# A change to a kernel

A Trainium2 kernel in raw Bass. Each change is traced through the code before it is run; then its result is given, and at the end why.

## The kernel

This version passes the check below. Parts that the changes do not touch are left out, as marked.

~~~python
from contextlib import ExitStack
import concourse.bass as bass
from concourse import mybir
F32 = mybir.dt.float32
BF16 = mybir.dt.bfloat16
I16 = mybir.dt.int16
I32 = mybir.dt.int32
ALU = mybir.AluOpType
ACT = mybir.ActivationFunctionType
AX = mybir.AxisListType
DVE_ONLY = [mybir.EngineType.DVE]
P = 128
H = 64
D = 128
D64 = 64
EPS = 1e-5
WIN = 64
RUNS = (13, 6, 4, 3)
PARTS = (1, 2, 3, 4)
CH = 128
UNITS = 13
GN = 4
GW = GN * P
FIRST_W = 2 * P
UPPER_AT = FIRST_W + 4 * GW + WIN
SUMS = UPPER_AT + 4 * GW + WIN
SLOTS = 5
X_SEMS = 8
DENSE = 15
LEAD_IN = 6
START_CLEAR = 512
APART = 2
ZONES = (0, 3, 1, 2)
def counts_of(c):
    if c == CH - 1:
        return [(0, 0, P), (1, 1, P)], [(6, 0, 2, H)]
    if c < 32:
        return [(0, 0, P), (1, 0, P)], [(12, 0, 0, P)]
    if c < 64:
        return [(0, 0, P), (1, 1, P)], []
    if c < 96:
        return [(0, 0, P), (1, 1, P), (0, 2, P), (1, 2, P)], []
    return [(0, 0, P), (1, 1, P), (0, 2, P), (1, 3, P)], []
def run_of(c):
    return RUNS[c // 32]
def first_edge(c):
    return c * 13 * P if c <= 32 else 32 * 13 * P + (c - 32) * 12 * P
def batches_of(c):
    q = c // 32
    if c == CH - 1:
        return [(0, 3, P, 0), (3, 3, P, 1), (6, 1, H, 0)]
    kinds = ((2,), (0, 1), (0, 1, 2), (0, 1, 0, 1))[q]
    return [(b * RUNS[q], RUNS[q], P, kinds[b]) for b in range(PARTS[q])]
def build_gnn(nc, x, dst, edge_attr_128, edge_attr_64, W_self, W_neigh, W_edge, W_final, b_final,
              W1, b1, W2, b2, out):
    N = x.shape[0]
    E = dst.shape[0]
    LAST_E = E - first_edge(CH - 1)
    assert LAST_E == 2 * 3 * P + H
    NT = -(-N // P)
    LAST_N = N - (NT - 1) * P
    ORDER, SIDE = [], []
# ... lines 63 to 72 left out
    SPLIT = low
    ORDER += range(DENSE)
    SIDE += ["dense"] * DENSE
    AT = {c: t for t, c in enumerate(ORDER)}
    NG = 1 + -(-(N - FIRST_W) // GW)
    def begin_of(g):
        return FIRST_W + (g - 1) * GW if g else 0
    def end_of(g):
        return min(N, begin_of(g + 1))
    def tiles_of(g):
        return -(-(end_of(g) - begin_of(g)) // P)
    def tile_of(g):
        return begin_of(g) // P
    def place(edge, sign):
        s = edge / E
        return N * s * s + sign * (11 * N * s * (s * (1 - s) / E) ** 0.5 + 12)
    reach = []
    for c, side in zip(ORDER, SIDE):
        lo, hi = place(first_edge(c), -1), place(first_edge(c + 1) if c < CH - 1 else E, 1) + WIN
        reach.append([0] if side == "dense" else [g for g in range(NG) if lo < end_of(g) and hi >= begin_of(g)])
    READY = [max(t for t in range(CH) if g in reach[t]) + 1 for g in range(NG)]
    SEQ = sorted(range(NG), key=lambda g: READY[g])
    TAKE = []
    for g in SEQ:
        TAKE.append(max(READY[g], TAKE[-1] + APART if TAKE else 0))
    TURN = {g: q for q, g in enumerate(SEQ)}
    LOWER = sorted({g for t in range(CH) if SIDE[t] != "top" for g in reach[t]})
    UPPER = sorted({g for t in range(CH) if SIDE[t] == "top" for g in reach[t]})
    BOTH = [g for g in LOWER if g in UPPER]
    FOLDS = [(q, a) for q, g in enumerate(SEQ) if g % 4 == 1
             for a in ([FIRST_W] if g > 1 and g in LOWER else []) + ([UPPER_AT] if g in UPPER else [])]
    def columns_of(g):
        at = [(0 if g == 0 else FIRST_W + (g - 1) % 4 * GW)] if g in LOWER else []
        return at + ([UPPER_AT + (g - 1) % 4 * GW] if g in UPPER else [])
    CLEARS = [(1, UPPER_AT + 3 * GW, UPPER_AT + 4 * GW + WIN), (1, UPPER_AT, UPPER_AT + GW), (2, START_CLEAR, FIRST_W + GW),
              (3, UPPER_AT + 2 * GW, UPPER_AT + 3 * GW), (4, UPPER_AT + GW, UPPER_AT + 2 * GW), (5, FIRST_W + GW, FIRST_W + 2 * GW),
              (6, FIRST_W + 2 * GW, FIRST_W + 3 * GW), (7, FIRST_W + 3 * GW, FIRST_W + 4 * GW + WIN)]
    for q, g in enumerate(SEQ):
        for at, other in ((FIRST_W, g + 4 if g and g in LOWER else 0), (UPPER_AT, g - 4 if g in UPPER else 0)):
# ... lines 112 to 115 left out
    def cleared(t):
        return sum(1 for k, _, _ in CLEARS if k + 2 <= t)
    def bounds(t):
        if SIDE[t] == "dense":
            return 0, FIRST_W
        done = CLEARS[:cleared(t)]
        free = {g for g in range(NG) if TAKE[TURN[g]] > t}
        if SIDE[t] == "bottom":
            lo = min(g for g in free if g) if 1 not in free else 0
            hi = lo
            while hi + 1 in LOWER and hi + 1 in free and (hi < 4 or TAKE[TURN[hi - 3]] + 11 <= t):
                hi += 1
            end = begin_of(hi + 1)
            for k, a, b in CLEARS[:8]:
                if k + 2 > t and a < UPPER_AT:
                    end = min(end, a)
            return begin_of(lo), end
        hi = max(free)
        lo = hi
        while lo - 1 in UPPER and lo - 1 in free and (lo - 1 > NG - 5 or TAKE[TURN[lo + 3]] + 11 <= t):
            lo -= 1
        return begin_of(lo), N + WIN if hi == NG - 1 else begin_of(hi + 1)
    for t in range(CH):
        lo, hi = bounds(t)
        assert SIDE[t] == "dense" or lo <= max(0, place(first_edge(ORDER[t]), -1)), (t, ORDER[t], lo, hi)
        assert hi >= min(N, place(first_edge(ORDER[t] + 1) if ORDER[t] < CH - 1 else E, 1)) + (0 if SIDE[t] == "dense" else WIN), (t, ORDER[t], lo, hi)
        assert SIDE[t] != "top" or t >= 6
    def changes(k):
        values = [bounds(AT[c])[k] for c in range(CH)]
        return [(c, values[c] - (values[c - 1] if c else 0)) for c in range(CH) if c == 0 or values[c] != values[c - 1]]
    STEPS = [changes(0), changes(1)]
    N_STEPS = max(len(s) for s in STEPS)
    SELF = []
    for q in range(NG - 1, -1, -1):
        t = min(TAKE[q] - 9, SELF[0] - 2 if SELF else CH)
        while any(t + 4 == r + 6 or t + 6 == r + 10 for r in TAKE):
            t -= 1
        SELF.insert(0, t)
    assert SELF[0] >= 0, SELF
    TICKS = CH + 13
    def x_done(q):
        return sum(32 if SEQ[k] == NG - 1 else 16 for k in range(q % X_SEMS, q + 1, X_SEMS))
    HOT_SUMS, ADDED, LOADED, in_slot = [0], [0], [], [0] * SLOTS
    for t, c in enumerate(ORDER):
        HOT_SUMS.append(HOT_SUMS[-1] + (2 if c >= 96 else 3))
        ADDED.append(ADDED[-1] + len(batches_of(c)))
        in_slot[t % SLOTS] += 64 if c == CH - 1 else 32
        LOADED.append(in_slot[t % SLOTS])
    tp_use, row_use = {}, {}
    for t in range(TICKS):
        for q in range(NG):
            if t == TAKE[q] + 6:
                tp_use["n", q] = len(tp_use)
            if t == TAKE[q] + 10:
                row_use["n", q] = len(row_use)
        for q in range(NG):
            if t == SELF[q] + 4:
                tp_use["s", q] = len(tp_use)
            if t == SELF[q] + 6:
                row_use["s", q] = len(row_use)
    assert len(tp_use) == len(row_use) == 2 * NG
    HOTS = 4
    AHEAD = 3
    BANKS = 3
    X_LEAD = 6
    WARM_UP = 5
    N_CONST = 10
    COPIED_AT = (1, 2, 3)
    GP, GR = 125, 16
    GC = E // (GP * GR)
    assert GC * GP * GR == E
    PASSES = GW // WIN
    GG = -(-N // GW)
    GEN_LAST = NT - (GG - 1) * GN
    with ExitStack() as ctx:
        def sb(name, shape, dt=F32):
            return ctx.enter_context(nc.sbuf_tensor(name, shape, dt))
        def sem(name):
            return ctx.enter_context(nc.semaphore(name))
        agg = sb("agg", [P, 3, SUMS])
        x0 = sb("x0", [P, NT, D])
        ring128 = sb("ring128", [P, SLOTS, UNITS, D])
        ring64 = sb("ring64", [P, SLOTS, UNITS, D64])
# ... lines 199 to 204 left out
        base_pair = base[0:1, :, :].rearrange("p c b -> p (c b)").bitcast(I32)
        hn = sb("hn", [P, GN, D])
        hT = sb("hT", [P, GW])
        own = sb("own", [P, GN, D])
        h2 = sb("h2", [P, GN, D])
        h2T = sb("h2T", [P, GW])
        hid = sb("hid", [P, GW])
        w_a = sb("w_a", [P, D])
        w_c = sb("w_c", [P, 2, D + 1])
        w1a = sb("w1a", [P, D])
        w1b = sb("w1b", [P, D])
        w2 = sb("w2", [P, D])
        b0_bc = sb("b0_bc", [P, D])
# ... lines 218 to 231 left out
        gen = sb("gen", [1, 1], I32)
        bn = sb("bn", [P, GN, 6])
        mv1 = sb("mv1", [P, 2, GN, 2])
        std1 = sb("std1", [P, 2, GN])
        rstd1 = sb("rstd1", [P, 2, GN])
        nmr1 = sb("nmr1", [P, 2, GN])
        bn2 = sb("bn2", [P, GN, 6])
        mv2 = sb("mv2", [P, 2, GN, 2])
        std2 = sb("std2", [P, 2, GN])
        rstd2 = sb("rstd2", [P, 2, GN])
        nmr2 = sb("nmr2", [P, 2, GN])
        deg = sb("deg", [P, GN])
        rdeg = sb("rdeg", [P, GN])
        SCRATCH = (3, 8)
        flat = x0[:, :, :].rearrange("p t f -> p (t f)")
        at = [begin_of(SCRATCH[0])]
        def scratch(cols):
            at[0] += cols
            assert at[0] <= end_of(SCRATCH[1])
            return flat[:, at[0] - cols:at[0]]
        rel_f = scratch(UNITS * P)
        dst_i = rel_f.bitcast(I32)
# ... lines 254 to 257 left out
        ps = ctx.enter_context(nc.psum_tensor("ps", [P, 8, 512], F32))
        BANK_NB, BANK_TP, BANK_ROW, BANK_HID = 3, 5, 6, 7
        ps_nb = ps[:, BANK_NB:BANK_NB + 2, 0:2 * (D + 1)].rearrange("p b (t c) -> p b t c", t=2)
        ps_tp, ps_row, ps_hid = ps[:, BANK_TP, :], ps[:, BANK_ROW, :], ps[:, BANK_HID, :]
        ps_base = ps[0:1, BANK_HID, :]
        ps_viol = ps[:, BANK_HID, 256:257]
        def ps_tab(q):
            return ps[:, BANK_NB + q, 0:UNITS * 32].rearrange("p (u c) -> p u c", u=UNITS)
        s_const, s_dve, s_passed = sem("s_const"), sem("s_dve"), sem("s_passed")
        s_dst_clear, s_dst0, s_dst, s_firsts, s_rel, s_tab, s_untab, s_base = (
# ... lines 268 to 270 left out
        s_load = [sem(f"s_load{i}") for i in range(SLOTS)]
        s_x = [sem(f"s_xin{i}") for i in range(X_SEMS)]
        s_xpad, s_hot, s_hotsum, s_mm, s_added, s_zero = (
            sem(n) for n in ("s_xpad", "s_hot", "s_hotsum", "s_mm", "s_added", "s_zero"))
        s_bn1, s_mv1, s_std1, s_rstd1, s_nmr1, s_hn, s_xb = (
            sem(n) for n in ("s_bn1", "s_mv1", "s_std1", "s_rstd1", "s_nmr1", "s_hn", "s_xb"))
        s_tp, s_tpc, s_row, s_rowc, s_self = (sem(n) for n in ("s_tp", "s_tpc", "s_row", "s_rowc", "s_self"))
        s_fold, s_nb, s_deg, s_x1, s_bn2, s_mv2, s_std2, s_rstd2, s_nmr2 = (
            sem(n) for n in ("s_fold", "s_nb", "s_deg", "s_x1", "s_bn2", "s_mv2", "s_std2", "s_rstd2", "s_nmr2"))
        s_h2, s_x1b, s_hid, s_hr, s_store = (sem(n) for n in ("s_h2", "s_x1b", "s_hid", "s_hr", "s_store"))
        s_gdst, s_gtab, s_gload, s_ghot, s_gmm, s_gev, s_gx, s_gstep, s_gst = (
            sem(n) for n in ("s_gdst", "s_gtab", "s_gload", "s_ghot", "s_gmm", "s_gev", "s_gx", "s_gstep", "s_gst"))
        GSTEPS = 16
# ... lines 284 to 289 left out
        def otherwise(eng, general):
            eng.wait_ge(s_gen, 1)
            again = eng.value_load(gen[0:1, 0:1], min_val=0, max_val=1)
            with eng.If(again > 0):
                general()
        def every_group(eng, group):
            with eng.Fori(0, GG - 1) as g:
                group(g)
            group(GG - 1)
        def apart(eng):
            eng.sem_inc(s_passed, 1)
        @block.sync
        def _(sp):
            sp.wait_ge(s_dst_clear, 1)
            z0 = 32 * UNITS * P
            sp.dma_start(dst_i[0:32, :], dst[0:z0].rearrange("(r e) -> r e", r=32)).then_inc(s_dst0, 16)
            def load_edges(t):
                c = ORDER[t]
                slot, e0, R = t % SLOTS, first_edge(c), run_of(c)
                if t >= SLOTS:
                    sp.wait_ge(s_mm, t - SLOTS + 1)
                nb = 2 if c == CH - 1 else PARTS[c // 32]
                e1 = e0 + nb * R * P
                for ring, feats in ((ring128, edge_attr_128), (ring64, edge_attr_64)):
                    sp.dma_start(ring[:, slot, 0:nb * R, :].rearrange("p (b r) f -> p b (r f)", b=nb),
                                 feats[e0:e1, :].rearrange("(b p r) f -> p b (r f)", p=P, r=R)).then_inc(s_load[slot], 16)
                    if c == CH - 1:
                        sp.dma_start(ring[0:H, slot, 6, :], feats[e1:E, :]).then_inc(s_load[slot], 16)
            load_edges(0)
            for r0, r1, e0, w in ((96, 126, first_edge(96), 12 * P), (126, 127, first_edge(126), 12 * P),
                                  (127, 128, first_edge(127), LAST_E), (32, 96, z0, 12 * P)):
                sp.dma_start(dst_i[r0:r1, 0:w], dst[e0:e0 + (r1 - r0) * w].rearrange("(r e) -> r e", e=w)).then_inc(s_dst, 16)
            rest = 12 * P - LAST_E
            sp.dma_start(dst_i[127:128, LAST_E:12 * P], dst[E - rest:E].rearrange("(r e) -> r e", r=1)).then_inc(s_dst, 16)
            for t in range(1, CH):
                load_edges(t)
            sp.wait_ge(s_store, 16 * (NG + 1))
            def general():
                sp.dma_start(gen_dst_i, dst.rearrange("(p e) -> p e", p=GP)).then_inc(s_gdst, 16)
                def group(g):
                    with sp.Fori(0, PASSES) as w:
                        with sp.Fori(0, GC) as c:
                            sp.wait_ge(s_gmm, (g * PASSES + w) * GC + c + 1)
                            for ring, feats in ((gen_r128, edge_attr_128), (gen_r64, edge_attr_64)):
                                sp.dma_start(ring, feats.rearrange("(p c r) f -> p c (r f)", p=GP, r=GR)[
                                    :, bass.ds(c, 1), :].rearrange("p o f -> p (o f)")).then_inc(s_gload, 16)
                    sp.wait_ge(s_gst, g * 32 + 32)
                    if not isinstance(g, int):
                        rows = x[bass.ds(g * GW, GW), :].rearrange("(j p) f -> p j f", p=P)
                        sp.dma_start(x0[:, 0:2, :], rows[:, 0:2, :]).then_inc(s_gx, 16)
                        sp.dma_start(x0[:, 2:4, :], rows[:, 2:4, :]).then_inc(s_gx, 16)
                        sp.wait_ge(s_gstep, g * GSTEPS + GSTEPS + 1)
                        rows = out[bass.ds(g * GW, GW), :].rearrange("(j p) f -> p j f", p=P)
                        sp.dma_start(rows[:, 0:2, :], x0[:, 0:2, :]).then_inc(s_gst, 16)
                        sp.dma_start(rows[:, 2:4, :], x0[:, 2:4, :]).then_inc(s_gst, 16)
                    else:
                        n0 = g * GW
                        sp.dma_start(x0[:, 0, :], x[n0:n0 + P, :]).then_inc(s_gx, 16)
                        sp.dma_start(x0[0:LAST_N, 1, :], x[n0 + P:N, :]).then_inc(s_gx, 16)
                        sp.wait_ge(s_gstep, g * GSTEPS + GSTEPS + 1)
                        sp.dma_start(out[n0:n0 + P, :], x0[:, 0, :]).then_inc(s_gst, 16)
                        sp.dma_start(out[n0 + P:N, :], x0[0:LAST_N, 1, :]).then_inc(s_gst, 16)
                        sp.wait_ge(s_gst, g * 32 + 64)
                every_group(sp, group)
            otherwise(sp, general)
        @block.gpsimd
        def _(pool):
            own_const = [0]
            def const(ins):
                own_const[0] += 1
                ins.then_inc(s_const, 1)
                pool.wait_ge(s_const, own_const[0])
            const(nc.gpsimd.memset(ident[:], 0.0))
            const(nc.gpsimd.affine_select(out=ident[:], in_=ident[:], compare_op=ALU.not_equal, fill=1.0, base=0,
                                          pattern=[[-1, P]], channel_multiplier=1))
            const(nc.gpsimd.iota(iota_win[:], pattern=[[1, WIN]], base=0, channel_multiplier=0,
                                 allow_small_or_imprecise_dtypes=True))
            const(nc.gpsimd.memset(ones_f[:], 1.0))
            const(nc.gpsimd.memset(ones_h[:], 1.0))
            const(nc.gpsimd.iota(chunk_no[:], pattern=[[0, 1]], base=0, channel_multiplier=1,
                                 allow_small_or_imprecise_dtypes=True))
            const(nc.gpsimd.memset(eps[:], EPS))
            const(nc.gpsimd.memset(w_c[:, :, :], 0.0))
            const(nc.gpsimd.memset(w_c[0:1, 0, D:D + 1], 1.0))
            const(nc.gpsimd.memset(w_c[H:H + 1, 1, D:D + 1], 1.0))
            assert own_const[0] == N_CONST
            nc.gpsimd.memset(x0[:, NT - 1, :], 0.0).then_inc(s_xpad, 1)
            def steps_of(k):
                made = STEPS[k]
                nc.gpsimd.memset(step_by[:, k, :], float(GW)).then_inc(s_steps, 1)
                pool.wait_ge(s_steps, 2 * k + 1)
                for i, (c, by) in enumerate(made):
                    last = nc.gpsimd.memset(steps[:, k, i:i + 1], float(c))
                    if by != GW:
                        last = nc.gpsimd.memset(step_by[:, k, i:i + 1], float(by))
                if len(made) < N_STEPS:
                    last = nc.gpsimd.memset(steps[:, k, len(made):N_STEPS], float(CH))
                last.then_inc(s_steps, 1)
            def add_b0(q):
                nt, j0 = tiles_of(SEQ[q]), tile_of(SEQ[q])
                pool.wait_ge(s_hn, q + 1)
                if q == 0:
                    pool.wait_ge(s_w, 160)
                rows = x0[:, j0:j0 + nt, :]
                nc.gpsimd.tensor_tensor(rows, rows, b0_bc[:, :].unsqueeze(1).to_broadcast([P, nt, D]), ALU.add).then_inc(s_xb, 1)
            def add_self(q):
                nt, j0 = tiles_of(SEQ[q]), tile_of(SEQ[q])
                pool.wait_ge(s_xb, q + 1)
                pool.wait_ge(s_rowc, row_use["s", q] + 1)
                rows = x0[:, j0:j0 + nt, :]
                nc.gpsimd.tensor_tensor(rows, rows, own[:, 0:nt, :], ALU.add).then_inc(s_self, 1)
            def add_b2(q):
                nt, j0 = tiles_of(SEQ[q]), tile_of(SEQ[q])
                pool.wait_ge(s_h2, q + 1)
                rows = x0[:, j0:j0 + nt, :]
                nc.gpsimd.tensor_tensor(rows, rows, b2_bc[:, :].unsqueeze(1).to_broadcast([P, nt, D]), ALU.add).then_inc(s_x1b, 1)
            def clear(k, a, b):
                done = [q for q in range(NG) if TAKE[q] + 9 == k]
                if done:
                    pool.wait_ge(s_hid, done[-1] + 1)
                else:
                    pool.wait_ge(s_mm, k)
                nc.gpsimd.memset(agg[:, :, a:b], 0.0).then_inc(s_zero, 1)
            def hot_sums(at):
                c = ORDER[at]
# ... lines 415 to 420 left out
                def add(out, a, b):
                    count[0] += 1
                    nc.gpsimd.tensor_tensor(out, a, b, ALU.add).then_inc(s_hotsum, 1)
                    return count[0]
                if c == CH - 1:
                    b = h[:, 0:6, :].rearrange("p (b r) n -> p b r n", r=3)
# ... lines 427 to 468 left out
        def _(pe):
            def warm_up():
                for i in range(WARM_UP):
                    nc.tensor.matmul(ps[:, 2, 0:P], ones_f[:], ident[:], start=True, stop=True)
            def table(q):
                pe.wait_ge(s_rel, ZONES.index(q) + 1)
                rows = rel_f[32 * q:32 * q + 32, :]
                R = RUNS[q]
                for u in range(R * PARTS[q]):
                    e0 = u // R * R * P
                    last = nc.tensor.transpose(ps_tab(q)[:, u, :], rows[:, e0:e0 + R * P].rearrange("c (p r) -> c r p", r=R)[:, u % R, :],
                                               ident[32 * q:32 * q + 32, 32 * q:32 * q + 32])
                if q == 3:
                    last = nc.tensor.transpose(ps_tab(q)[0:H, 12, :], rows[:, 6 * P:6 * P + H], ident[96:128, 96:128])
                last.then_inc(s_tab, 1)
            def bases():
                pe.wait_ge(s_firsts, 1)
                for b in range(4):
                    last = nc.tensor.matmul(ps_base[:, b * CH:(b + 1) * CH], firsts[:, b:b + 1], ident[:], start=True, stop=True)
                last.then_inc(s_psbase, 1)
            def weights(k):
                if k == 0:
                    pe.wait_ge(s_w, 160)
                    pe.wait_ge(s_base, 1)
                    for h in range(2):
                        last = nc.tensor.transpose(ps_hid[:, h * P:(h + 1) * P], wf_raw[:, h * P:(h + 1) * P], ident[:])
                    last.then_inc(s_wps, 1)
                elif k == 1:
                    pe.wait_ge(s_wsb, 1)
                    nc.tensor.matmul(ps_hid[:, 0:D], ws_raw, wfT[:, 0, :], start=True, stop=True)
                    nc.tensor.matmul(ps_hid[:, D:2 * D], wn_raw, wfT[:, 1, :], start=True, stop=True).then_inc(s_wps, 1)
                else:
                    pe.wait_ge(s_wsb, 2)
                    nc.tensor.matmul(ps_hid[H:P, 0:D], we_raw, t1, start=True, stop=True)
                    nc.tensor.matmul(ps_hid[0:H, D:2 * D], we_raw, t1, start=True, stop=True).then_inc(s_wps, 1)
            def verdict():
                pe.wait_ge(s_viol, 1)
                pe.wait_ge(s_wsb, 3)
                nc.tensor.matmul(ps_viol, ones_f[:], nviol[:], start=True, stop=True).then_inc(s_psviol, 1)
            def sums(t):
# ... lines 509 to 517 left out
                for i, (u0, R, K, kind) in enumerate(batches_of(c)):
# ... lines 519 to 530 left out
                    o += 3 * WIN if kind == 2 else 2 * WIN
                assert o <= 512
                while upper or lower:
                    here = []
# ... lines 535 to 538 left out
                    for (u, K, o), feats in here:
                        nc.tensor.matmul(bank[feats, o:o + WIN], ring64[0:K, slot, u, :], onehot[0:K, hot, u, :],
                                         start=False, stop=True, skip_group_check=True)
                sums_of_hots, single = counts_of(c)
                halves = onehot[:, hot, :, :].bitcast(BF16).rearrange("p u (n h) -> p u n h", h=2)
                for u, h, i, K in single:
                    nc.tensor.matmul(bank[h * H:h * H + H, places[i][h]:places[i][h] + WIN], ones_h[0:K, :], halves[0:K, u, :, 1],
                                     start=False, stop=True, skip_group_check=True)
                pe.wait_ge(s_hotsum, HOT_SUMS[t + 1])
                for k, (h, i, K) in enumerate(sums_of_hots):
                    last = nc.tensor.matmul(bank[h * H:h * H + H, places[i][h]:places[i][h] + WIN], ones_h[0:K, :], hot_sum[0:K, hot, k, :],
                                            start=False, stop=True, skip_group_check=True)
                last.then_inc(s_mm, 1)
            def turn(key, rows, ready):
                q = key[1]
                pe.wait_ge(ready, q + 1)
                pe.wait_ge(s_untab, 4)
                if tp_use[key]:
                    pe.wait_ge(s_tpc, tp_use[key])
                for j in range(tiles_of(SEQ[q])):
                    last = nc.tensor.transpose(ps_tp[:, j * P:(j + 1) * P], rows[:, j, :], ident[:])
                last.then_inc(s_tp, 1)
            def own_part(q):
                pe.wait_ge(s_tpc, tp_use["s", q] + 1)
                pe.wait_ge(s_wsb, 3)
                if row_use["s", q]:
                    pe.wait_ge(s_rowc, row_use["s", q])
                for j in range(tiles_of(SEQ[q])):
                    last = nc.tensor.matmul(ps_row[:, j * D:(j + 1) * D], hT[:, j * P:(j + 1) * P], w_a[:], start=True, stop=True)
                last.then_inc(s_row, 1)
            def neigh(q):
                g = SEQ[q]
                pe.wait_ge(s_added, ADDED[min(CH, TAKE[q])])
                for i, (k, _) in enumerate(FOLDS):
                    if k == q:
                        pe.wait_ge(s_fold, 2 * i + 2)
                if q:
                    pe.wait_ge(s_x1, q)
                else:
                    pe.wait_ge(s_untab, 4)
                parts = [(a, k) for a in columns_of(g) for k in range(2)]
                for j in range(tiles_of(g)):
                    for i, (a, k) in enumerate(parts):
                        last = nc.tensor.matmul(ps_nb[:, j // 2, j % 2, :], agg[:, 1 + k, a + j * P:a + (j + 1) * P], w_c[:, k, :],
                                                start=i == 0, stop=i == len(parts) - 1)
                last.then_inc(s_nb, 1)
            def hidden(q):
                g = SEQ[q]
                w = tiles_of(g) * P
                if q:
                    pe.wait_ge(s_hr, q)
                else:
                    pe.wait_ge(s_gen, 1)
                for i, a in enumerate(columns_of(g)):
                    nc.tensor.matmul(ps_hid[:, 0:w], w1b[:], agg[:, 0, a:a + w], start=i == 0, stop=False)
                pe.wait_ge(s_tpc, tp_use["n", q] + 1)
                nc.tensor.matmul(ps_hid[:, 0:w], w1a[:], h2T[:, 0:w], start=False, stop=True).then_inc(s_hid, 1)
            def output(q):
                pe.wait_ge(s_hr, q + 1)
                if row_use["n", q]:
                    pe.wait_ge(s_rowc, row_use["n", q])
                for j in range(tiles_of(SEQ[q])):
                    last = nc.tensor.matmul(ps_row[:, j * D:(j + 1) * D], hid[:, j * P:(j + 1) * P], w2[:], start=True, stop=True)
                last.then_inc(s_row, 1)
            pe.wait_ge(s_const, N_CONST)
            warm_up()
            table(0)
            for t in range(TICKS):
                if t < CH:
                    sums(t)
                if t == 0:
                    bases()
                if t < 3:
                    table(ZONES[t + 1])
                if 1 <= t <= 3:
                    weights(t - 1)
                if t == 12:
                    verdict()
                for q in range(NG):
                    if t == TAKE[q] + 8:
                        hidden(q)
                    if t == TAKE[q] + 10:
                        output(q)
                for q in range(NG):
                    if t == SELF[q] + 6:
# ... lines 624 to 633 left out
            def general():
                tot = ps[:, 0, 0:2 * WIN].rearrange("p (a n) -> p a n", a=2)
                halves = gen_hot.bitcast(BF16).rearrange("p r (n h) -> p r n h", h=2)
                pe.sem_inc(s_gmm, 1)
                def chunk(i, first):
                    pe.wait_ge(s_gload, i * 32 + 32)
                    apart(pe)
                    pe.wait_ge(s_ghot, i + 1)
                    apart(pe)
                    for r in range(GR):
                        new = first and r == 0
                        nc.tensor.matmul(tot[0:H, 0, :], gen_r128[:, r * D:r * D + H], gen_hot[:, r, :], start=new, stop=True, skip_group_check=True)
                        nc.tensor.matmul(tot[H:P, 0, :], gen_r128[:, r * D + H:(r + 1) * D], gen_hot[:, r, :], start=new, stop=True, skip_group_check=True)
                        nc.tensor.matmul(tot[H:P, 1, :], gen_r64[:, r * D64:(r + 1) * D64], gen_hot[:, r, :], start=False, stop=True, skip_group_check=True)
                        last = nc.tensor.matmul(tot[0:H, 1, :], ones_h[0:GP, :], halves[:, r, :, 1], start=False, stop=True, skip_group_check=True)
                    last.then_inc(s_gmm, 1)
                def group(g):
                    with pe.Fori(0, PASSES) as w:
                        pe.wait_ge(s_gev, g * PASSES + w + 1)
                        apart(pe)
                        chunk((g * PASSES + w) * GC, True)
                        with pe.Fori(1, GC) as c:
                            chunk((g * PASSES + w) * GC + c, False)
                    k = g * GSTEPS
                    nt = GEN_LAST if isinstance(g, int) else GN
                    pe.wait_ge(s_gstep, k + 4)
                    apart(pe)
                    for j in range(nt):
                        last = nc.tensor.transpose(ps_tp[:, j * P:(j + 1) * P], hn[:, j, :], ident[:])
                    last.then_inc(s_gstep, 1)
                    pe.wait_ge(s_gstep, k + 6)
                    apart(pe)
                    for j in range(nt):
                        nc.tensor.matmul(ps_row[:, j * D:(j + 1) * D], hT[:, j * P:(j + 1) * P], w_a[:], start=True, stop=True)
                        last = nc.tensor.matmul(ps_nb[:, j // 2, j % 2, :], agg[:, 1, j * P:(j + 1) * P], w_c[:, 0, :], start=True, stop=True)
                    last.then_inc(s_gstep, 1)
                    pe.wait_ge(s_gstep, k + 11)
                    apart(pe)
                    for j in range(nt):
                        last = nc.tensor.transpose(ps_tp[:, j * P:(j + 1) * P], h2[:, j, :], ident[:])
                    last.then_inc(s_gstep, 1)
                    pe.wait_ge(s_gstep, k + 13)
                    apart(pe)
                    w = nt * P
                    nc.tensor.matmul(ps_hid[:, 0:w], w1b[:], agg[:, 0, 0:w], start=True, stop=False)
                    nc.tensor.matmul(ps_hid[:, 0:w], w1a[:], h2T[:, 0:w], start=False, stop=True).then_inc(s_gstep, 1)
                    pe.wait_ge(s_gstep, k + 15)
                    apart(pe)
                    for j in range(nt):
                        last = nc.tensor.matmul(ps_row[:, j * D:(j + 1) * D], hid[:, j * P:(j + 1) * P], w2[:], start=True, stop=True)
                    last.then_inc(s_gstep, 1)
                every_group(pe, group)
            otherwise(pe, general)
        @block.scalar
        def _(act):
            for tile, src in ((ws_raw, W_self), (wn_raw, W_neigh), (wf_raw, W_final), (we_raw, W_edge),
                              (w1a[:], W1[0:D, :]), (w1b[:], W1[D:2 * D, :]), (w2[:], W2),
                              (b0_bc[:], b_final.partition_broadcast(P)), (b2_bc[:], b2.partition_broadcast(P)),
                              (b1_col[:], b1.rearrange("(p o) -> p o", o=1))):
                act.dma_start(tile, src).then_inc(s_w, 16)
            def load_x(q):
                g = SEQ[q]
                n0, n1, j0 = begin_of(g), end_of(g), tile_of(g)
                if q >= X_SEMS:
                    act.wait_ge(s_x[q % X_SEMS], x_done(q - X_SEMS))
                if SCRATCH[0] <= g <= SCRATCH[1]:
                    act.wait_ge(s_viol, 1)
                    act.wait_ge(s_wsb, 3)
                if g == NG - 1:
                    act.wait_ge(s_xpad, 1)
                    m = n1 - LAST_N
                    act.dma_start(x0[:, j0:NT - 1, :], x[n0:m, :].rearrange("(j p) f -> p j f", p=P)).then_inc(s_x[q % X_SEMS], 16)
                    act.dma_start(x0[0:LAST_N, NT - 1, :], x[m:n1, :]).then_inc(s_x[q % X_SEMS], 16)
                else:
                    act.dma_start(x0[:, j0:j0 + tiles_of(g), :], x[n0:n1, :].rearrange("(j p) f -> p j f", p=P)).then_inc(s_x[q % X_SEMS], 16)
            def store(q):
                g = SEQ[q]
                n0, n1, j0 = begin_of(g), end_of(g), tile_of(g)
                act.wait_ge(s_rowc, row_use["n", q] + 1)
                if g == NG - 1:
                    m = n1 - LAST_N
                    act.dma_start(out[n0:m, :].rearrange("(j p) f -> p j f", p=P), x0[:, j0:NT - 1, :]).then_inc(s_store, 16)
                    act.dma_start(out[m:n1, :], x0[0:LAST_N, NT - 1, :]).then_inc(s_store, 16)
                else:
                    act.dma_start(out[n0:n1, :].rearrange("(j p) f -> p j f", p=P), x0[:, j0:j0 + tiles_of(g), :]).then_inc(s_store, 16)
            def inputs(t):
                for q in range(NG):
                    if t == SELF[q] - X_LEAD:
                        load_x(q)
            for t in range(-X_LEAD, 0):
                inputs(t)
            act.wait_ge(s_const, N_CONST)
            def weights(k):
                act.wait_ge(s_wps, k + 1)
                if k == 0:
                    nc.scalar.copy(wfT, ps_hid[:, 0:2 * P].rearrange("p (h o) -> p h o", h=2)).then_inc(s_wsb, 1)
                elif k == 1:
                    nc.scalar.copy(w_a[:], ps_hid[:, 0:D])
                    nc.scalar.copy(t1, ps_hid[:, D:2 * D]).then_inc(s_wsb, 1)
                else:
                    nc.scalar.copy(w_c[H:P, 0, 0:D], ps_hid[H:P, 0:D])
                    nc.scalar.copy(w_c[0:H, 1, 0:D], ps_hid[0:H, D:2 * D]).then_inc(s_wsb, 1)
            def std_1(q):
                act.wait_ge(s_mv1, q + 1)
                nt, u = tiles_of(SEQ[q]), q % 2
                nc.scalar.activation(std1[:, u, 0:nt], mv1[:, u, 0:nt, 1], ACT.Sqrt, bias=eps[:], scale=1.0).then_inc(s_std1, 1)
            def norm_1(q):
                act.wait_ge(s_nmr1, q + 1)
                if q:
                    act.wait_ge(s_tp, tp_use["s", q - 1] + 1)
                u, j0 = q % 2, tile_of(SEQ[q])
                for j in range(tiles_of(SEQ[q])):
                    last = nc.scalar.activation(hn[:, j, :], x0[:, j0 + j, :], ACT.Relu, bias=nmr1[:, u, j:j + 1], scale=rstd1[:, u, j:j + 1])
                last.then_inc(s_hn, 1)
            def turned_1(q):
                w = tiles_of(SEQ[q]) * P
                act.wait_ge(s_tp, tp_use["s", q] + 1)
                if q:
                    act.wait_ge(s_row, row_use["s", q - 1] + 1)
                nc.scalar.copy(hT[:, 0:w], ps_tp[:, 0:w]).then_inc(s_tpc, 1)
            def own_rows(q):
                nt = tiles_of(SEQ[q])
                act.wait_ge(s_row, row_use["s", q] + 1)
                if q:
                    act.wait_ge(s_self, q)
                nc.scalar.copy(own[:, 0:nt, :].rearrange("p t f -> p (t f)"), ps_row[:, 0:nt * D]).then_inc(s_rowc, 1)
            def std_2(q):
                act.wait_ge(s_mv2, q + 1)
                nt, u = tiles_of(SEQ[q]), q % 2
                nc.scalar.activation(std2[:, u, 0:nt], mv2[:, u, 0:nt, 1], ACT.Sqrt, bias=eps[:], scale=1.0).then_inc(s_std2, 1)
            def norm_2(q):
                act.wait_ge(s_nmr2, q + 1)
                if q:
                    act.wait_ge(s_tp, tp_use["n", q - 1] + 1)
                u, j0 = q % 2, tile_of(SEQ[q])
                for j in range(tiles_of(SEQ[q])):
                    last = nc.scalar.activation(h2[:, j, :], x0[:, j0 + j, :], ACT.Relu, bias=nmr2[:, u, j:j + 1], scale=rstd2[:, u, j:j + 1])
                last.then_inc(s_h2, 1)
            def turned_2(q):
                w = tiles_of(SEQ[q]) * P
                act.wait_ge(s_tp, tp_use["n", q] + 1)
                if q:
                    act.wait_ge(s_hid, q)
                nc.scalar.copy(h2T[:, 0:w], ps_tp[:, 0:w]).then_inc(s_tpc, 1)
            def hidden(q):
                w = tiles_of(SEQ[q]) * P
                act.wait_ge(s_hid, q + 1)
                if q:
                    act.wait_ge(s_row, row_use["n", q - 1] + 1)
                nc.scalar.activation(hid[:, 0:w], ps_hid[:, 0:w], ACT.Relu, bias=b1_col[:], scale=1.0).then_inc(s_hr, 1)
            for t in range(TICKS + 1):
                inputs(t)
# ... lines 786 to 810 left out
            def general():
                def group(g):
                    k = g * GSTEPS
                    nt = GEN_LAST if isinstance(g, int) else GN
                    w = nt * P
                    act.wait_ge(s_gstep, k + 2)
                    apart(act)
                    nc.scalar.activation(std1[:, 0, 0:nt], mv1[:, 0, 0:nt, 1], ACT.Sqrt, bias=eps[:], scale=1.0).then_inc(s_gstep, 1)
                    act.wait_ge(s_gstep, k + 5)
                    apart(act)
                    nc.scalar.copy(hT[:, 0:w], ps_tp[:, 0:w]).then_inc(s_gstep, 1)
                    act.wait_ge(s_gstep, k + 8)
                    apart(act)
                    nc.scalar.activation(std2[:, 0, 0:nt], mv2[:, 0, 0:nt, 1], ACT.Sqrt, bias=eps[:], scale=1.0).then_inc(s_gstep, 1)
                    act.wait_ge(s_gstep, k + 10)
                    apart(act)
                    for j in range(nt):
                        last = nc.scalar.activation(h2[:, j, :], x0[:, j, :], ACT.Relu, bias=nmr2[:, 0, j:j + 1], scale=rstd2[:, 0, j:j + 1])
                    last.then_inc(s_gstep, 1)
                    act.wait_ge(s_gstep, k + 12)
                    apart(act)
                    nc.scalar.copy(h2T[:, 0:w], ps_tp[:, 0:w]).then_inc(s_gstep, 1)
                    act.wait_ge(s_gstep, k + 14)
                    apart(act)
                    nc.scalar.activation(hid[:, 0:w], ps_hid[:, 0:w], ACT.Relu, bias=b1_col[:], scale=1.0).then_inc(s_gstep, 1)
                every_group(act, group)
            otherwise(act, general)
        @block.vector
        def _(dve):
            linked = [0]
            def link(ins):
                linked[0] += 1
                ins.then_inc(s_dve, 1)
                dve.wait_ge(s_dve, linked[0])
            def relative(q):
                rows = slice(32 * q, 32 * q + 32)
                b, w = PARTS[q], RUNS[q] * P
                e = rel_f[rows, 0:b * w].rearrange("c (b e) -> c b e", b=b)
                i = dst_i[rows, 0:b * w].rearrange("c (b e) -> c b e", b=b)
                nc.vector.tensor_tensor(e, i, firsts[rows, 0:b].unsqueeze(2).to_broadcast([32, b, w]), ALU.subtract).then_inc(s_rel, 1)
            def copy_table(q):
                i = ZONES.index(q)
                dve.wait_ge(s_tab, i + 1)
                n = RUNS[q] * PARTS[q]
                if q == 3:
                    link(nc.vector.tensor_copy(rel[:, q, 0:n, :], ps_tab(q)[:, 0:n, :]))
                    nc.vector.tensor_copy(rel[0:H, q, 6, 31:32], ps_tab(q)[0:H, 12, 31:32]).then_inc(s_untab, 1)
                else:
                    nc.vector.tensor_copy(rel[:, q, 0:n, :], ps_tab(q)[:, 0:n, :]).then_inc(s_untab, 1)
            def one_hots(t, part=0, parts=1):
                c = ORDER[t]
                if t == 0:
                    dve.wait_ge(s_const, N_CONST)
                dve.wait_ge(s_untab, ZONES.index(c // 32) + 1)
                n = 7 if c == CH - 1 else RUNS[c // 32] * PARTS[c // 32]
                a, b = n * part // parts, n * (part + 1) // parts
                made = nc.vector.tensor_tensor(onehot[:, t % HOTS, a:b, :], iota_win[:, :].unsqueeze(1).to_broadcast([P, b - a, WIN]),
                                               rel[:, c // 32, a:b, c % 32].unsqueeze(2).to_broadcast([P, b - a, WIN]), ALU.is_equal)
                if part == parts - 1:
                    made.then_inc(s_hot, 1)
            def load_bases(c):
                nodes = []
                for k in range((len(batches_of(c)) + 1) // 2):
                    _, (both,) = nc.values_load_multi_w_load_instructions(
                        base_pair[0:1, 2 * c + k:2 * c + k + 1], engines=DVE_ONLY, min_val=0, max_val=(SUMS - WIN - 1) * 65537,
                        skip_runtime_bounds_check_because="the table holds places among the sums")
                    nodes += [(both & 65535).with_bounds(min_val=0, max_val=SUMS - WIN - 1),
                              (both >> 16).with_bounds(min_val=0, max_val=SUMS - WIN - 1)]
                return nodes[:len(batches_of(c))]
            def adds(t):
                c = ORDER[t]
# ... lines 882 to 887 left out
                for i, (u0, R, K, kind) in enumerate(batches_of(c)):
                    planes = (slice(0, 2), slice(0, 3, 2), slice(0, 3))[kind]
                    w = 3 if kind == 2 else 2
                    if ADDED[t] + i:
                        dve.wait_ge(s_added, ADDED[t] + i)
                    here = agg[:, planes, bass.ds(nodes[i], WIN)]
                    nc.vector.tensor_tensor(here, ps[:, t % BANKS, o:o + w * WIN].rearrange("p (a n) -> p a n", a=w), here,
                                            ALU.add).then_inc(s_added, 1)
# ... lines 896 to 900 left out
                    if i == 0 and t + 1 < CH:
                        places[t + 1] = load_bases(ORDER[t + 1])
            n0, n1, part = 12 * P, UNITS * P, LAST_E
            def check_bounds():
                dve.wait_ge(s_steps, 4)
                nc.vector.memset(chk[:], 0.0)
                link(nc.vector.tensor_scalar(steps[:, :, :], steps[:, :, :], chunk_no[:, 0:1], None, ALU.is_le))
                link(nc.vector.tensor_tensor(steps[:, :, :], steps[:, :, :], step_by[:, :, :], ALU.mult))
                nc.vector.tensor_reduce(bound[:, :], steps[:, :, :], AX.X, ALU.add)
                nc.vector.tensor_reduce(chk[:, 5:6], firsts[:], AX.X, ALU.max)
                link(nc.vector.tensor_reduce(chk[:, 6:7], firsts[:], AX.X, ALU.min))
                nc.vector.tensor_tensor(chk[:, 6:7], chk[:, 6:7], bound[:, 0:1], ALU.is_lt)
                link(nc.vector.tensor_scalar(bound[:, 1:2], bound[:, 1:2], float(WIN), float(N - 1), ALU.subtract, ALU.min))
                link(nc.vector.tensor_tensor(chk[:, 5:6], chk[:, 5:6], bound[:, 1:2], ALU.is_gt))
            def check_largest():
                nc.vector.tensor_reduce(chk[:, 0:1], rel_f[:, 0:n0], AX.X, ALU.max)
                link(nc.vector.tensor_reduce(chk[0:32, 1:2], rel_f[0:32, n0:n1], AX.X, ALU.max))
                link(nc.vector.tensor_scalar(chk[:, 0:2], chk[:, 0:2], float(WIN), None, ALU.is_ge))
            def check_smallest():
                nc.vector.tensor_reduce(chk[:, 2:3], rel_f[:, 0:part], AX.X, ALU.min)
                nc.vector.tensor_reduce(chk[0:96, 3:4], rel_f[0:96, part:n0], AX.X, ALU.min)
                nc.vector.tensor_reduce(chk[96:127, 3:4], rel_f[96:127, part:n0], AX.X, ALU.min)
                link(nc.vector.tensor_reduce(chk[0:32, 4:5], rel_f[0:32, n0:n1], AX.X, ALU.min))
                link(nc.vector.tensor_scalar(chk[:, 2:5], chk[:, 2:5], 0.0, None, ALU.is_lt))
                nc.vector.tensor_reduce(nviol[:], chk[:, 0:7], AX.X, ALU.add).then_inc(s_viol, 1)
            def verdict():
                dve.wait_ge(s_psviol, 1)
                nc.vector.tensor_scalar(gen[0:1, :], ps_viol[0:1, :], 0.5, None, ALU.is_ge).then_inc(s_gen, 1)
            def stats_1(q):
                dve.wait_ge(s_x[q % X_SEMS], x_done(q))
                nt, u, j0 = tiles_of(SEQ[q]), q % 2, tile_of(SEQ[q])
                if q:
                    dve.wait_ge(s_mv1, q)
                for j in range(nt):
                    last = nc.vector.bn_stats(bn[:, j, :], x0[:, j0 + j, :])
                last.then_inc(s_bn1, 1)
                dve.wait_ge(s_bn1, q + 1)
                for j in range(nt):
                    last = nc.vector.bn_aggr(mv1[:, u, j, :], bn[:, j, :])
                last.then_inc(s_mv1, 1)
            def scale_1(q):
                nt, u = tiles_of(SEQ[q]), q % 2
                dve.wait_ge(s_std1, q + 1)
                nc.vector.reciprocal(rstd1[:, u, 0:nt], std1[:, u, 0:nt]).then_inc(s_rstd1, 1)
                dve.wait_ge(s_rstd1, q + 1)
                nc.vector.scalar_tensor_tensor(nmr1[:, u, 0:nt], mv1[:, u, 0:nt, 0], -1.0, rstd1[:, u, 0:nt], ALU.mult,
                                               ALU.mult).then_inc(s_nmr1, 1)
            def fold(i):
                q, first = FOLDS[i]
                dve.wait_ge(s_added, ADDED[min(CH, TAKE[q])])
                a, behind = agg[:, :, first:first + WIN], agg[:, :, first + 4 * GW:first + 4 * GW + WIN]
                nc.vector.tensor_tensor(a, a, behind, ALU.add).then_inc(s_fold, 1)
                dve.wait_ge(s_fold, 2 * i + 1)
                nc.vector.memset(behind, 0.0).then_inc(s_fold, 1)
                dve.wait_ge(s_fold, 2 * i + 2)
            def layer_0(q):
                nt, j0 = tiles_of(SEQ[q]), tile_of(SEQ[q])
                dve.wait_ge(s_nb, q + 1)
                nc.vector.tensor_scalar(deg[:, 0:nt].rearrange("p (b t) -> p b t", t=2), ps_nb[:, 0:nt // 2, :, D], 1.0, None,
                                        ALU.max).then_inc(s_deg, 1)
                dve.wait_ge(s_deg, 2 * q + 1)
# ... lines 962 to 964 left out
                for j in range(nt):
                    row = x0[:, j0 + j, :]
                    last = nc.vector.scalar_tensor_tensor(row, ps_nb[:, j // 2, j % 2, 0:D], rdeg[:, j:j + 1], row, ALU.mult, ALU.add)
                last.then_inc(s_x1, 1)
            def stats_2(q):
                nt, u, j0 = tiles_of(SEQ[q]), q % 2, tile_of(SEQ[q])
                dve.wait_ge(s_x1, q + 1)
                if q:
                    dve.wait_ge(s_mv2, q)
                for j in range(nt):
                    last = nc.vector.bn_stats(bn2[:, j, :], x0[:, j0 + j, :])
                last.then_inc(s_bn2, 1)
                dve.wait_ge(s_bn2, q + 1)
                for j in range(nt):
                    last = nc.vector.bn_aggr(mv2[:, u, j, :], bn2[:, j, :])
                last.then_inc(s_mv2, 1)
            def scale_2(q):
                nt, u = tiles_of(SEQ[q]), q % 2
                dve.wait_ge(s_std2, q + 1)
                nc.vector.reciprocal(rstd2[:, u, 0:nt], std2[:, u, 0:nt]).then_inc(s_rstd2, 1)
                dve.wait_ge(s_rstd2, q + 1)
                nc.vector.scalar_tensor_tensor(nmr2[:, u, 0:nt], mv2[:, u, 0:nt, 0], -1.0, rstd2[:, u, 0:nt], ALU.mult,
                                               ALU.mult).then_inc(s_nmr2, 1)
            def result(q):
                nt, j0 = tiles_of(SEQ[q]), tile_of(SEQ[q])
                dve.wait_ge(s_row, row_use["n", q] + 1)
                dve.wait_ge(s_x1b, q + 1)
                rows = x0[:, j0:j0 + nt, :]
                nc.vector.tensor_tensor(rows, ps_row[:, 0:nt * D].rearrange("p (t f) -> p t f", t=nt), rows, ALU.add).then_inc(s_rowc, 1)
            nc.vector.memset(dst_i[96:128, LAST_E:12 * P], 0).then_inc(s_dst_clear, 1)
            nc.vector.memset(agg[:, :, 0:START_CLEAR], 0.0).then_inc(s_zero, 1)
            dve.wait_ge(s_dst0, 16)
            link(nc.vector.tensor_copy(firsts[0:32, :], dst_i[0:32, 0:1].to_broadcast([32, 4])))
# ... lines 998 to 1127 left out
            def link_g(ins):
                nc.vector.drain()
            otherwise(dve, general)
_USED = ['x', 'dst', 'edge_attr_128', 'edge_attr_64', 'L0_gnn_W_self', 'L0_gnn_W_neigh', 'L0_gnn_W_edge',
         'L0_gnn_W_final', 'L0_gnn_b_final', 'L1_gnn_W1', 'L1_gnn_b1', 'L1_gnn_W2', 'L1_gnn_b2']
def kernel(**inputs):
# ... lines 1134 to 1139 left out
    for name in _USED:
        a = _np.ascontiguousarray(inputs[name])
        arrays[f"in_{name}_dram"] = a
        args.append(nc.dram_tensor(f"in_{name}_dram", a.shape, _mybir.dt.from_np(a.dtype), kind="ExternalInput").ap())
    args.append(nc.dram_tensor("out_0_dram", inputs['x'].shape, _mybir.dt.float32, kind="ExternalOutput").ap())
# ... lines 1145 to 1148 left out
~~~

## The check

Each version is built for the chip and then run in the instruction-level simulator with its race detector on. The run must end, and the outputs must be finite and agree with the reference within bounds. A version can fail by a data race, a semaphore race, a deadlock, NaN or inf, wrong values, a read of memory that it has not written, or a refusal by the build. The simulator fills memory that was never written with NaN and refuses most reads of bytes that still belong to an earlier tile. The race detector takes semaphore waits and drains, with what follows from them, as order. Queue order serves between TensorE's matmuls and transposes, except in the row-tile case below; on another engine it does not order a compute instruction's write after an earlier compute instruction's read, whatever the distance. It also counts as data races, when nothing orders them, two engines on one PSUM bank and 32-partition quadrant, reads included; two matmuls from different row tiles of one tiling mode into one bank and quadrant; and two Pool instructions in which different Q7 cores both read or both write the same 16 partitions, the cores being counted from each operand's start partition. A wait on an engine's compute instruction covers its earlier compute instructions. Most reads of SBUF or PSUM bytes last written under another tensor's name are refused, padding included.

## Change 1, to the kernel above

~~~diff
--- before.py
+++ after.py
@@ -152,9 +152,10 @@
             t -= 1
         SELF.insert(0, t)
     assert SELF[0] >= 0, SELF
+    assert all((end_of(g) - begin_of(g)) % tiles_of(g) == 0 for g in range(NG))
     TICKS = CH + 13
     def x_done(q):
-        return sum(32 if SEQ[k] == NG - 1 else 16 for k in range(q % X_SEMS, q + 1, X_SEMS))
+        return sum(16 for k in range(q % X_SEMS, q + 1, X_SEMS))
     HOT_SUMS, ADDED, LOADED, in_slot = [0], [0], [], [0] * SLOTS
     for t, c in enumerate(ORDER):
         HOT_SUMS.append(HOT_SUMS[-1] + (2 if c >= 96 else 3))
@@ -323,7 +324,7 @@
             sp.dma_start(dst_i[127:128, LAST_E:12 * P], dst[E - rest:E].rearrange("(r e) -> r e", r=1)).then_inc(s_dst, 16)
             for t in range(1, CH):
                 load_edges(t)
-            sp.wait_ge(s_store, 16 * (NG + 1))
+            sp.wait_ge(s_store, 16 * NG)
             def general():
                 sp.dma_start(gen_dst_i, dst.rearrange("(p e) -> p e", p=GP)).then_inc(s_gdst, 16)
                 def group(g):
@@ -373,7 +374,7 @@
             const(nc.gpsimd.memset(w_c[0:1, 0, D:D + 1], 1.0))
             const(nc.gpsimd.memset(w_c[H:H + 1, 1, D:D + 1], 1.0))
             assert own_const[0] == N_CONST
-            nc.gpsimd.memset(x0[:, NT - 1, :], 0.0).then_inc(s_xpad, 1)
+            nc.gpsimd.memset(x0[:, NT - GN:NT, :], 0.0).then_inc(s_xpad, 1)
             def steps_of(k):
                 made = STEPS[k]
                 nc.gpsimd.memset(step_by[:, k, :], float(GW)).then_inc(s_steps, 1)
@@ -579,7 +580,7 @@
                 parts = [(a, k) for a in columns_of(g) for k in range(2)]
                 for j in range(tiles_of(g)):
                     for i, (a, k) in enumerate(parts):
-                        last = nc.tensor.matmul(ps_nb[:, j // 2, j % 2, :], agg[:, 1 + k, a + j * P:a + (j + 1) * P], w_c[:, k, :],
+                        last = nc.tensor.matmul(ps_nb[:, j // 2, j % 2, :], agg[:, 1 + k, a + j:a + tiles_of(g) * P:tiles_of(g)], w_c[:, k, :],
                                                 start=i == 0, stop=i == len(parts) - 1)
                 last.then_inc(s_nb, 1)
             def hidden(q):
@@ -590,7 +591,8 @@
                 else:
                     pe.wait_ge(s_gen, 1)
                 for i, a in enumerate(columns_of(g)):
-                    nc.tensor.matmul(ps_hid[:, 0:w], w1b[:], agg[:, 0, a:a + w], start=i == 0, stop=False)
+                    sums_128 = agg[:, 0, a:a + w].rearrange("f (p j) -> f j p", j=tiles_of(g))
+                    nc.tensor.matmul(ps_hid[:, 0:w], w1b[:], sums_128, start=i == 0, stop=False)
                 pe.wait_ge(s_tpc, tp_use["n", q] + 1)
                 nc.tensor.matmul(ps_hid[:, 0:w], w1a[:], h2T[:, 0:w], start=False, stop=True).then_inc(s_hid, 1)
             def output(q):
@@ -701,21 +703,14 @@
                     act.wait_ge(s_wsb, 3)
                 if g == NG - 1:
                     act.wait_ge(s_xpad, 1)
-                    m = n1 - LAST_N
-                    act.dma_start(x0[:, j0:NT - 1, :], x[n0:m, :].rearrange("(j p) f -> p j f", p=P)).then_inc(s_x[q % X_SEMS], 16)
-                    act.dma_start(x0[0:LAST_N, NT - 1, :], x[m:n1, :]).then_inc(s_x[q % X_SEMS], 16)
-                else:
-                    act.dma_start(x0[:, j0:j0 + tiles_of(g), :], x[n0:n1, :].rearrange("(j p) f -> p j f", p=P)).then_inc(s_x[q % X_SEMS], 16)
+                nt, m = tiles_of(g), (n1 - n0) // tiles_of(g)
+                act.dma_start(x0[0:m, j0:j0 + nt, :], x[n0:n1, :].rearrange("(p j) f -> p j f", j=nt)).then_inc(s_x[q % X_SEMS], 16)
             def store(q):
                 g = SEQ[q]
                 n0, n1, j0 = begin_of(g), end_of(g), tile_of(g)
                 act.wait_ge(s_rowc, row_use["n", q] + 1)
-                if g == NG - 1:
-                    m = n1 - LAST_N
-                    act.dma_start(out[n0:m, :].rearrange("(j p) f -> p j f", p=P), x0[:, j0:NT - 1, :]).then_inc(s_store, 16)
-                    act.dma_start(out[m:n1, :], x0[0:LAST_N, NT - 1, :]).then_inc(s_store, 16)
-                else:
-                    act.dma_start(out[n0:n1, :].rearrange("(j p) f -> p j f", p=P), x0[:, j0:j0 + tiles_of(g), :]).then_inc(s_store, 16)
+                nt, m = tiles_of(g), (n1 - n0) // tiles_of(g)
+                act.dma_start(out[n0:n1, :].rearrange("(p j) f -> p j f", j=nt), x0[0:m, j0:j0 + nt, :]).then_inc(s_store, 16)
             def inputs(t):
                 for q in range(NG):
                     if t == SELF[q] - X_LEAD:
~~~

### Trace

1. The hunks, in order:
   - A new assert requires each group's rows to divide by its tiles, and `x_done` counts 16 per load for every group.
   - SP's wait on `s_store` drops to `16 * NG`.
   - Pool's padding memset grows from `x0[:, NT - 1, :]` to `x0[:, NT - GN:NT, :]`.
   - `neigh` takes its stationary operand from `agg` with a step of `tiles_of(g)`.
   - `hidden` takes its moving operand through `"f (p j) -> f j p"`.
   - `load_x` and `store` use one DMA per group, laid out `"(p j) f -> p j f"`, on partitions `0:m`.

2. Sizes come first, because the assert depends on N.
   - E follows from `LAST_E == 832` and `first_edge(127)` = 32·13·128 + 95·12·128 = 199168, giving 200000.
   - N is not printed. The general path's last group loads `x[n0:n0 + P]` and then `x[n0 + P:N]` into `LAST_N` partitions, so N mod 512 = 128 + LAST_N.
   - With FIRST_W = 256, the last fast group then holds 384 + LAST_N rows in 4 tiles.
   - Group 0 is 256/2 = 128 and the middle groups are 512/4 = 128, so both divide.
   - The last group divides exactly when LAST_N is a multiple of 4. N = 12500 fits the residue (12500 − 24·512 = 212, LAST_N = 84), and 468/4 = 117.
   - For that candidate the assert holds. It remains conditional on the unprinted N, though an assert written for this one shape would be expected to hold for it.
   - The same candidate gives NT = 98, NG = 25, `begin_of(24)` = 256 + 23·512 = 12032 and `tile_of` = 94.

3. Do the load semaphores still match their waits?
   - `load_x` now issues one DMA with `then_inc(s_x[q % X_SEMS], 16)` for every group, and `x_done(q)` sums 16 for each earlier use of that semaphore. For q = 0 it is 16, for q = 8 it is 32, and for q = 24 it is 64.
   - `act.wait_ge(s_x[q % X_SEMS], x_done(q - X_SEMS))` still keeps one load in flight per semaphore, so partial completions from two DMAs cannot mix.
   - `stats_1` waits for `x_done(q)`, the full count. The two sides agree.

4. Could SP's store wait be short or never met? `store` runs once for each q, with one increment of 16, so the total is 16·25 = 400 = `16 * NG`. The removed last-tile store took its 16 with it. Only the full total meets the wait, so every output store has landed before SP enters `otherwise`.

5. Which bytes does the wider memset touch?
   - It covers tiles NT−4..NT−1, that is 94..97 for the candidate, exactly the last group's `j0:j0 + nt`.
   - The load fills partitions 0:117 of all four tiles, leaving 117:128 of each to the memset. Under the old layout only tile 97 had missing rows, so the wider clear is needed.
   - `act.wait_ge(s_xpad, 1)` stays under `if g == NG - 1` before the DMA, which orders the overlapping write.
   - DVE's read follows through `s_x`: memset, `s_xpad`, DMA, `s_x`, `bn_stats`.
   - The scratch views over `x0` end at `end_of(8)`, well below tile 94. No overlap.
   - Padding rows have variance 0, and `std_1` adds `eps`, so they stay finite. They go on through `add_b0`, `add_self` and `layer_0` with `deg` clamped at 1.

6. Which node sits where? After the load, `x0[p, j0 + j]` holds node n0 + p·nt + j. The normalisation, transposes and `own_part` work per tile: `hT[:, j*P + p]` is that node, and `ps_row[p, j*D:]` returns it to the same place. `own` and `add_self` keep (p, j). These stages do not depend on which node is at (p, j).

7. Do the neighbour sums follow the new order?
   - Sums are indexed by node: column a + i belongs to node n0 + i.
   - The new stationary slice is `agg[:, 1 + k, a + j:a + tiles_of(g) * P:tiles_of(g)]`.
   - With nt = 4, j = 0 takes a, a+4, …, a+508, which is 128 columns. j = 3 takes a+3, …, a+511, also ceil(509/4) = 128.
   - With nt = 2, j = 1 takes a+1, …, a+255, 128 columns.
   - Output partition p therefore receives node p·nt + j, as `x0` needs.
   - For the last group, p ≥ 117 reads columns from a+468 upward. The union over j is still a..a+511, the range the old tiles read, so the waits on `s_added` and `s_fold` cover the same bytes.

8. Is the strided stationary operand legal? Dim 0 still steps partitions, and the free dimension has a step of 4 fp32 elements and a count of 128. The Trainium skill takes later dimensions as element steps along the partition, and 4 fits easily. Stepped slices of `agg` already occur as `slice(0, 3, 2)`. It costs SBUF line efficiency only.

9. Does `hidden` add matching columns?
   - `h2T[:, j*P + p]` is node p·nt + j.
   - `sums_128` orders columns as (j, p), with steps 1 and nt. Flat position 128 is (j = 1, p = 0), column a + 1, node n0 + 1. Position 511 is (3, 127), column a + 511.
   - The `h2T` matmul at position 128 also has node 1·1 + 0·4 = 1. The accumulated operands agree for `i == 0` and for a second column set.
   - The output stays within one 2 KiB bank at 512 fp32 values, with the same start and stop.

10. Is a moving operand of shape [128, 4, 128] against `ps_hid[:, 0:w]` accepted? Element counts agree, 512 and 512 (256 for group 0), and the hardware takes several free dimensions. The Trainium skill does not say how the builder compares operand ranks in a matmul. No printed line shows a matmul with differing ranks, so some risk of refusal stays. The rearrange itself splits w = nt·128 by j = nt exactly.

11. Are the DMAs in bounds and correctly ordered?
    - `x[n0:n1, :].rearrange("(p j) f -> p j f", j=nt)` gives [m, nt, 128], with m = 128 for groups 0..23 and 117 for the last. The SBUF side is `x0[0:m, j0:j0 + nt, :]`, the same shape, with dim 0 the partition.
    - For 117 partitions an HWDGE copy uses 13 engines by the divisor rule in the Trainium skill, and the sequencer supplies the other 3 increments. The wait for 16 still means landed.
    - `store` keeps `act.wait_ge(s_rowc, row_use["n", q] + 1)` and writes the exact inverse mapping, so each row reaches its own place. Stored ranges are disjoint between groups.

12. Does the general branch depend on the old layout? It reloads `x0[:, 0:4]` with its own `"(j p)"` mapping, reads `agg` by contiguous tiles, and stores likewise, after the `s_store` wait. It still uses `LAST_N`. `layer_0`'s left-out lines 962 to 964 and the left-out parts of `adds` and `sums` cannot be judged, and the diff leaves them alone.

13. Weighing: layout, semaphore totals and padding all agree. The riskiest new access is the permuted `sums_128` read, which is closed by `h2T` sharing the same (j, p) order. The remaining doubts are the unprinted N in the assert and the mixed ranks in the matmul, both of which would be build refusals. The forecast is a pass.

Verdict before the run: it passes the check (chance of passing: 88 in 100).

### Result

The version passed the check. It also gave the right result on a Trainium2 chip.

## Why change 1 passed

A near version failed with a data race:

~~~text
RaceCondition: Serialization hazard (Pool instruction with Q7 core 0 writing SBUF partitions 96-111 then Pool instruction with Q7 core 6 writing SBUF partitions 96-111): the earlier instruction is Pool instruction #16 and engine Pool is only synchronized with Pool instructions through #15 when the current instruction issues; two Q7 cores both reading, or both writing, the same 16 SBUF partitions at the same time can corrupt data and hang the Pool engine (seen on trn2 hardware). Make the Pool engine wait for the earlier instruction's completion before it issues the current one.
Earlier instruction:
[cut]
~~~

From that version to this one:

~~~diff
--- before.py
+++ after.py
@@ -375,5 +375,5 @@
             const(nc.gpsimd.memset(w_c[H:H + 1, 1, D:D + 1], 1.0))
             assert own_const[0] == N_CONST
-            nc.gpsimd.memset(x0[96:P, NT - GN:NT, :], 0.0).then_inc(s_xpad, 1)
+            nc.gpsimd.memset(x0[:, NT - GN:NT, :], 0.0).then_inc(s_xpad, 1)
             def steps_of(k):
                 made = STEPS[k]
~~~

The closest risk was the widened Pool memset. The near version wrote `x0[96:P, NT - GN:NT, :]`, so its operand started at partition 96 and, by the check's rule that cores are counted from the operand's start partition, core 0 served partitions 96-111. The message names a Pool instruction in which core 0 writes 96-111, followed by one in which core 6 writes them, with nothing making Pool wait in between. The sliced memset is the earlier one, since it is the only line that differs and its operand starts at 96; the cut message does not print either operand.

The passing line, `nc.gpsimd.memset(x0[:, NT - GN:NT, :], 0.0)`, starts at partition 0, so core k keeps partitions 16k to 16k+15 as in the full-height Pool instruction after it. No two cores then meet on a slice. The rule comes from the message and from the check's statement of how cores are counted.

The rest holds because `x0`, the stepped `agg` slice, `sums_128` and `h2T` all place node p·nt + j at position p of tile j, and `store` inverts that. The wider clear covers the last group's rows beyond `m`, ordered before the load by `s_xpad`.

The trace in hindsight. The forecast was right. Steps 5, 7 and 9 decided it: padding, neighbour sums and hidden sums all follow the new row order. Step 5 ordered the memset against the load but did not compare its Q7 cores with those of the full-height Pool instruction after it, which is where the near version failed.

Step 10's "No printed line shows a matmul with differing ranks" stands: in `weights`, `chunk` and the other printed matmuls the operands are two-dimensional.

N = 12500 in step 2 was a guess from a residue. The pass settles the assert and the build's acceptance of the three-dimensional moving operand. Step 12 rested partly on left-out lines.

To carry over. When a Pool memset's partition range is changed, check the start partition of the Pool instructions around it: on trn2 the cores are counted from the operand's start, so a memset slice starting at 96 beside an instruction that writes the full height needs a wait for the earlier one's completion, or an explicit drain, between them.
